# A change to a kernel

A Trainium2 kernel in raw Bass. Each change is traced through the code before it is run; then its result is given, and at the end why.

## The inputs

From the reference program:

~~~python
kernel_name = 'mk_prb_d1_jaxref_r8_d2275f'
_drawn_inputs = setup_inputs
def setup_inputs(seed: int=0):
    np.random.seed(seed)
    _w = jnp.asarray
    def _L0_attn_setup():
        import jax, jax.numpy as jnp
        import numpy as np
        B, S, E, H = (2, 256, 128, 8)
        DH = E // H
        F = DH // 2
        key = jax.random.key(seed)
        ks = jax.random.split(key, 7)
        sc = E ** (-0.5)
        return {'x': jax.random.normal(ks[0], (B, S, E), dtype=jnp.float32), 'Wq': jax.random.normal(ks[1], (E, E), dtype=jnp.float32) * sc, 'Wk': jax.random.normal(ks[2], (E, E), dtype=jnp.float32) * sc, 'Wv': jax.random.normal(ks[3], (E, E), dtype=jnp.float32) * sc, 'norm_w': jnp.ones((H, DH), dtype=jnp.float32), 'Wo': jax.random.normal(ks[4], (E, E), dtype=jnp.float32) * sc, 'bo': jnp.zeros((E,), dtype=jnp.float32), 'diff_weight': jnp.float32(0.2)}
    _L0_attn_in = _L0_attn_setup()
    def _L0_ffn_setup():
        import jax, jax.numpy as jnp
        import numpy as np
        D_MODEL, FF_DIM = (128, 256)
        N_SHARED, N_ROUTED, TOP_K = (1, 8, 2)
        BATCH, SEQ = (2, 256)
        key = jax.random.key(seed)
        ks = jax.random.split(key, 8)
        init = lambda k, shape: jax.random.normal(k, shape, jnp.float32) * 0.02
        x = jax.random.normal(ks[0], (BATCH, SEQ, D_MODEL), jnp.float32)
        Wg = init(ks[1], (D_MODEL, N_ROUTED))
        Ws1 = init(ks[2], (D_MODEL, FF_DIM))
        Ws3 = init(ks[3], (D_MODEL, FF_DIM))
        Ws2 = init(ks[4], (FF_DIM, D_MODEL))
        We1 = init(ks[5], (N_ROUTED, D_MODEL, FF_DIM))
        We3 = init(ks[6], (N_ROUTED, D_MODEL, FF_DIM))
        We2 = init(ks[7], (N_ROUTED, FF_DIM, D_MODEL))
        return {'x': x, 'Wg': Wg, 'Ws1': Ws1, 'Ws3': Ws3, 'Ws2': Ws2, 'We1': We1, 'We3': We3, 'We2': We2}
    _L0_ffn_in = _L0_ffn_setup()
    _d = {'L0_attn_x': _L0_attn_in['x'], 'L0_attn_Wq': _L0_attn_in['Wq'], 'L0_attn_Wk': _L0_attn_in['Wk'], 'L0_attn_Wv': _L0_attn_in['Wv'], 'L0_attn_norm_w': _L0_attn_in['norm_w'], 'L0_attn_Wo': _L0_attn_in['Wo'], 'L0_attn_bo': _L0_attn_in['bo'], 'L0_attn_diff_weight': _L0_attn_in['diff_weight'], 'L0_ffn_Wg': _L0_ffn_in['Wg'], 'L0_ffn_Ws1': _L0_ffn_in['Ws1'], 'L0_ffn_Ws3': _L0_ffn_in['Ws3'], 'L0_ffn_Ws2': _L0_ffn_in['Ws2'], 'L0_ffn_We1': _L0_ffn_in['We1'], 'L0_ffn_We3': _L0_ffn_in['We3'], 'L0_ffn_We2': _L0_ffn_in['We2']}
    _x0 = _d['L0_attn_x']
    _d['L0_attn_x'] = jax.random.normal(jax.random.fold_in(jax.random.key(seed), 1), (8, 512, 128), dtype=_x0.dtype)
    del _x0
    return _d
def setup_inputs(seed=0):
    import zlib
    import numpy as np
    out = dict(_drawn_inputs(seed))
    spreads = {'L0_attn_norm_w': (1.0, 0.2), 'L0_attn_bo': (0.0, 0.1)}
    factors = {'L0_ffn_Wg': 8.0,
     'L0_ffn_Ws1': 8.0,
     'L0_ffn_Ws3': 8.0,
     'L0_ffn_Ws2': 8.0,
     'L0_ffn_We1': 8.0,
     'L0_ffn_We3': 8.0,
     'L0_ffn_We2': 8.0}
    for name, (base, spread) in spreads.items():
        noise = np.random.default_rng([zlib.crc32(name.encode()), seed]).standard_normal(out[name].shape)
        drawn = base * np.exp(spread * noise) if base else spread * noise
        out[name] = jnp.asarray(drawn.astype(out[name].dtype))
    for name, factor in factors.items():
        out[name] = (out[name] * factor).astype(out[name].dtype)
    return out
~~~

## The kernel

This version passes the check below. Parts that the changes do not touch are left out, as marked.

~~~python
import concourse.bass as bass
from concourse import mybir
from contextlib import ExitStack
def differential_attention_moe_block(
    nc: bass.Bass,
    x_in: bass.AP,
    Wq: bass.AP,
    Wk: bass.AP,
    Wv: bass.AP,
    norm_w: bass.AP,
    Wo: bass.AP,
    bo: bass.AP,
# ... lines 13 to 21 left out
):
# ... lines 23 to 28 left out
    BATCH, SEQ, D = x_in.shape
    H, DH = norm_w.shape
    MAPS = 2
    FD = DH // MAPS
    HM = H * MAPS
    E = We1.shape[0]
    FF = We1.shape[2]
    TOPK, SHARED = 2, 1
    P = 128
    QT = SEQ // P
    PARTS = 3
    TERMS = PARTS * PARTS * FD
    ROWS = TERMS + PARTS
# ... lines 42 to 44 left out
    GROUPS = HM // 4
    TILES = HM * QT
    UNITS = HM * QT // 2
    VW = 32
    NP = 8
    NHB = 4
    FC = FF // P
    CH = (E + SHARED) * FC
    RCH = E * FC
# ... lines 54 to 59 stand in the diff
    m_scr = nc.dram_tensor("m_scr", (2, PARTS, HM, SEQ), bf16, kind="Internal").ap()
    w_scr = nc.dram_tensor("w_scr", (2, E * SEQ), f32, kind="Internal").ap()
    ctx = ExitStack()
    with ctx:
        def sb(name, shape, dt=f32):
            return ctx.enter_context(nc.sbuf_tensor(name, shape, dt))
# ... lines 66 to 70 left out
        ident_b = sb("ident_b", [P, P], bf16)
# ... lines 72 to 79 left out
        bos = sb("bos", [P, 1])
# ... lines 81 to 85 left out
        half = sb("half", [P, QT])
        one = sb("one", [P, 1])
        scrap = sb("scrap", [P, 1])
        rank = sb("rank", [P, QT, E])
        xin = sb("xin", [P, QT, D])
        xc = sb("xc", [P, QT, D])
        sq = sb("sq", [P, QT, D])
# ... lines 93 to 97 left out
        qparts = sb("qparts", [P, PARTS, SEQ], bf16)
        kparts = sb("kparts", [P, PARTS, SEQ], bf16)
        ones_b = sb("ones_b", [PARTS, SEQ], bf16)
        qop = [sb(f"qop{i}", [ROWS, HM, SEQ], bf16) for i in range(2)]
        kop = [sb(f"kop{i}", [ROWS, HM, SEQ], bf16) for i in range(2)]
        vop = [sb(f"vop{i}", [P, QT, H, VW]) for i in range(2)]
        rowmax = sb("rowmax", [P, HM, QT])
        mpad = sb("mpad", [P, QT, P], bf16)
        mparts = mpad[:, :, 0:PARTS * HM].rearrange("p t (a m) -> p t a m", a=PARTS)
        mres = sb("mres", [P, QT, 2, HM])
        mrows = sb("mrows", [PARTS * HM, SEQ], bf16)
# ... lines 109 to 125 left out
        qres = probs[:, NP - 2, :]
        kres = probs[:, NP - 1, :]
# ... lines 128 to 132 left out
        yT = nT
        res = sb("res", [P, QT, D])
        w_raw = res
        S = [pb(f"S{i}", [P, 2, SEQ]) for i in range(2)]
        ST = [pb(f"ST{i}", [P, SEQ]) for i in range(3)]
        O = pb("O", [P, SEQ])
        s_wraw, s_small, s_wbig = sem("w_raw_loaded"), sem("small_loaded"), sem("w_big_loaded")
        s_id, s_wT, s_wTc, s_const = sem("ident_set"), sem("wT_ready"), sem("wT_copied"), sem("const_steps")
        s_half, s_pad, s_v0, s_w13, s_kone = sem("half_set"), sem("pad_set"), sem("v_set"), sem("w13_split"), sem("k_ones_set")
# ... lines 142 to 144 left out
        s_q, s_k, s_v, s_g = sem("q_ready"), sem("k_ready"), sem("v_ready"), sem("g_ready")
        s_q1, s_k1, s_vc, s_z = sem("q1_ready"), sem("k1_ready"), sem("v_copied"), sem("z_copied")
        s_qr, s_kr, s_q3, s_k3 = sem("q_res"), sem("k_res"), sem("q_split"), sem("k_split")
        s_qst, s_kst, s_ql, s_kl = sem("q_stored"), sem("k_stored"), [sem("q_loaded0"), sem("q_loaded1")], [sem("k_loaded0"), sem("k_loaded1")]
        s_eg, s_tk, s_rwT, s_rwc = sem("gate_exp"), sem("top_steps"), sem("rwT_ready"), sem("rwT_copied")
        s_rws, s_rwb = sem("rw_stored"), [sem(f"rw_loaded{n}") for n in range(NRW)]
        s_s, s_mx, s_ms, s_mT, s_mc = sem("s_ready"), sem("max_ready"), sem("max_split"), sem("mT_ready"), sem("m_copied")
        s_mst, s_ml = sem("m_stored"), sem("m_loaded")
        s_st, s_p, s_av, s_oe = sem("st_ready"), sem("probs_ready"), sem("av_done"), sem("o_copied")
        s_ot, s_on, s_nT, s_nc = sem("oT_ready"), sem("o_steps"), sem("nT_ready"), sem("nT_copied")
        s_h1, s_h3, s_si, s_hm, s_hw = sem("h1_ready"), sem("h3_ready"), sem("silu_ready"), sem("hid_ready"), sem("hidw_ready")
        s_y, s_wo, s_yc, s_u = sem("down_done"), sem("y_ready"), sem("y_copied"), sem("u_ready")
        s_rs, s_rp = sem("ln_pow"), sem("rms_pow")
        s_rank, s_warm, s_ones = sem("rank_set"), sem("table_warm"), sem("ones_set")
        s_hh, s_hl = sem("hh_ready"), sem("hl_ready")
        s_xr, s_out, s_ost = sem("xres_loaded"), sem("res_ready"), sem("out_stored")
        block = ctx.enter_context(nc.Block())
        def batches(eng, attend, ffn):
            attend(0, 0, more=True, behind=False)
            with eng.Fori(0, BATCH // 2 - 1) as i:
                for par in range(2):
                    ffn(2 * i + par, par, more=True, prep=True)
                    attend(2 * i + par + 1, 1 - par, more=True, behind=True)
            ffn(BATCH - 2, 0, more=True, prep=False)
            attend(BATCH - 1, 1, more=False, behind=True)
            ffn(BATCH - 1, 1, more=False, prep=False)
        @block.sync
        def _(sp):
            sp.dma_start(xin[:, :, :], x_in[0].rearrange("(t p) d -> p t d", p=P)).then_inc(s_xin, 16)
            for j, w in enumerate((Wq, Wk, Wv, Wo)):
                sp.dma_start(w_raw[:, j, :], w).then_inc(s_wraw, 16)
            sp.dma_start(nw_col[:, :], norm_w.rearrange("h (e o) -> (h e) o", o=1)).then_inc(s_small, 16)
            sp.dma_start(bo_col[:, :], bo.rearrange("(d o) -> d o", o=1)).then_inc(s_small, 16)
            sp.dma_start(dw_col[:, :], diff_weight.partition_broadcast(P)).then_inc(s_small, 16)
            sp.dma_start(wg[:, :], Wg).then_inc(s_small, 16)
            sp.dma_start(w2[:, 0, :, :], Ws2.rearrange("(c f) d -> f c d", f=P)).then_inc(s_wbig, 16)
            for c in range(FC):
                sp.dma_start(w2[:, 1:, c, :], We2[:, c * P:(c + 1) * P, :].rearrange("e f d -> f e d"))\
                  .then_inc(s_wbig, 16)
            def load_x(x):
                sp.wait_ge(s_ln, LN_STEPS * (x - 1) + 3)
                sp.dma_start(xin[:, :, :], x_in[x].rearrange("(t p) d -> p t d", p=P)).then_inc(s_xin, 16)
            def lay_qk(x, par):
                sp.wait_ge(s_q3, 3 * x + 3)
                sp.dma_start(q_scr[par].rearrange("a p t -> p a t"), qparts[:, :, :]).then_inc(s_qst, 16)
                sp.wait_ge(s_k3, 3 * x + 3)
                sp.dma_start(k_scr[par, 0:PARTS].rearrange("a p t -> p a t"), kparts[:, :, :]).then_inc(s_kst, 16)
                sp.dma_start(k_scr[par, PARTS:].rearrange("a p t -> p a t"), kparts[:, 0:PARTS - 1, :])\
                  .then_inc(s_kst, 16)
                R = PARTS * FD
                sp.wait_ge(s_qst, 16 * x + 16)
                for r in range(PARTS):
                    sp.dma_start(qop[par][r * R:(r + 1) * R, :, :],
                                 q_scr[par].rearrange("a (f m) t -> (a f) m t", m=HM)).then_inc(s_ql[par], 16)
                sp.wait_ge(s_kst, 32 * x + 32)
                for r in range(PARTS):
# ... lines 201 to 211 stand in the diff
            def load_rw(x, par):
                sp.wait_ge(s_rws, 16 * x + 16)
                sp.wait_ge(s_hw, RCH * x)
                for e in range(NRW):
                    sp.dma_start(rwb[:, e, :], w_scr[par, e * SEQ:(e + 1) * SEQ].partition_broadcast(P))\
                      .then_inc(s_rwb[e], 16)
            def load_res(b):
                sp.dma_start(res[:, :, :], x_in[b].rearrange("(t p) d -> p t d", p=P)).then_inc(s_xr, 16)
            load_x(1)
            sp.wait_ge(s_ones, 1)
            for i in range(2):
                sp.dma_start(kop[i][TERMS:ROWS, :, :], ones_b[:, :].unsqueeze(1).to_broadcast([PARTS, HM, SEQ]))\
# ... lines 224 to 232 stand in the diff
                sp.wait_ge(s_out, b + 1)
                sp.dma_start(out[b].rearrange("(t p) d -> p t d", p=P), res[:, :, :]).then_inc(s_ost, 16)
            def attend(b, par, more, behind):
                if behind:
                    store_out(b - 1)
                    sp.wait_ge(s_ost, 16 * b)
                    load_res(b)
            def ffn(b, par, more, prep):
                if prep:
# ... lines 242 to 248 stand in the diff
                if more:
                    load_rw(b + 1, 1 - par)
            batches(sp, attend, ffn)
            store_out(BATCH - 1)
            sp.wait_ge(s_ost, 16 * BATCH)
        @block.gpsimd
        def _(gp):
            nc.gpsimd.memset(half[:, :], -0.5).then_inc(s_half, 1)
            nc.gpsimd.memset(one[:, :], 1.0).then_inc(s_half, 1)
            nc.gpsimd.memset(ident[:, :], 0.0).then_inc(s_id, 1)
            nc.gpsimd.memset(ident_b[:, :], 0.0).then_inc(s_id, 1)
            gp.wait_ge(s_id, 2)
            for m in (ident, ident_b):
                nc.gpsimd.affine_select(out=m[:, :], in_=m[:, :], compare_op=ALU.not_equal, fill=1.0, base=0,
                                        pattern=[[-1, P]], channel_multiplier=1).then_inc(s_id, 1)
            def split(x, n, s_res, s_parts, parts, r):
                if n == 0:
                    gp.wait_ge(s_res, x + 1)
                    nc.gpsimd.tensor_tensor(parts[:, 1, :], r, ones, ALU.mult).then_inc(s_parts, 1)
# ... lines 268 to 270 left out
                if n == 2:
                    gp.wait_ge(s_parts, 3 * x + 2)
                    nc.gpsimd.tensor_tensor(parts[:, 2, :], r, ones, ALU.mult).then_inc(s_parts, 1)
            def split_q(x, n):
                split(x, n, s_qr, s_q3, qparts, qres)
            def split_k(x, n):
                split(x, n, s_kr, s_k3, kparts, kres)
            def split_x(x, par):
                gp.wait_ge(s_xTc, x + 1)
                nc.gpsimd.tensor_tensor(xh[par][:, :], xT[:, :], ones, ALU.mult).then_inc(s_xs, 1)
# ... lines 281 to 289 left out
            def norm_pow(x):
                gp.wait_ge(s_ln, LN_STEPS * x + 6)
                nc.gpsimd.tensor_tensor(ln_s[:, 4, :], ln_s[:, 3, :], half[:, :], ALU.pow).then_inc(s_rs, 1)
            def rms_pow(b):
                gp.wait_ge(s_on, OE_STEPS * b + 4 * QT + 3)
                nc.gpsimd.tensor_tensor(o_st[:, 0, :], o_st[:, 1, :], half[:, :], ALU.pow).then_inc(s_rp, 1)
# ... lines 296 to 303 left out
            nc.gpsimd.memset(mpad[:, :, :], 0.0).then_inc(s_pad, 1)
# ... lines 305 to 332 left out
            def ffn(b, par, more, prep):
                for c in range(CH):
# ... lines 335 to 338 left out
                    if c >= SHARED * FC:
# ... lines 340 to 342 left out
                        gp.wait_ge(s_hm, CH * b + c + 1)
                        nc.gpsimd.tensor_tensor(hid[:, c % NHB, :], hid[:, c % NHB, :], rwb[:, e % NRW, :],
                                                ALU.mult).then_inc(s_hw, 1)
# ... lines 346 to 349 left out
                if prep:
                    gp.wait_ge(s_h3, CH * (b + 1))
# ... lines 352 to 354 left out
        def _(act):
            def copy_xT(x):
                act.wait_ge(s_xT, x + 1)
                if x is not 0:
                    act.wait_ge(s_xs, 2 * x)
                    act.wait_ge(s_g, x)
                nc.scalar.activation(xT[:, :], ST[1][:, :], ACT.Copy).then_inc(s_xTc, 1)
            def copy_q(x):
                act.wait_ge(s_q, x + 1)
                if x is not 0:
                    act.wait_ge(s_qst, 16 * x)
                nc.scalar.activation(qparts[:, 0, :], ST[2][:, :], ACT.Copy).then_inc(s_q1, 1)
            def copy_k(x):
                act.wait_ge(s_k, x + 1)
                if x is not 0:
                    act.wait_ge(s_kst, 32 * x)
                nc.scalar.activation(kparts[:, 0, :], ST[0][:, :], ACT.Copy).then_inc(s_k1, 1)
            def copy_v(x, par):
                act.wait_ge(s_v, x + 1)
                nc.scalar.activation(vop[par][:, :, :, 0:DH],
                                     ST[1][:, :].rearrange("p (t h e) -> p t h e", t=QT, h=H),
                                     ACT.Copy).then_inc(s_vc, 1)
            def copy_z(x, bank):
                act.wait_ge(s_g, x + 1)
                nc.scalar.activation(zg[:, :, :].rearrange("p t e -> p (t e)"), ST[bank][:, 0:QT * E], ACT.Copy)\
                   .then_inc(s_z, 1)
            def gate_exp(x):
                act.wait_ge(s_z, x + 1)
                act.wait_ge(s_tk, TOP_STEPS * x)
                nc.scalar.activation(eg[:, :, :], zg[:, :, :], ACT.Exp, scale=-1.0).then_inc(s_eg, 1)
            def copy_rwT(x, bank=0):
# ... lines 386 to 395 stand in the diff
                nc.scalar.activation(wqkvT[:, j, :].rearrange("p (f m) -> p m f", m=HM),
                                     ST[0][:, j * P:(j + 1) * P].rearrange("p (m f) -> p m f", m=HM),
                                     ACT.Copy).then_inc(s_wTc, 1)
            nc.scalar.activation(wqkvT[:, 2, :], ST[0][:, 2 * P:3 * P], ACT.Copy).then_inc(s_wTc, 1)
            copy_xT(0)
# ... lines 401 to 403 left out
            copy_v(0, 0)
            copy_z(0, 2)
            gate_exp(0)
            copy_xT(1)
            copy_q(1)
# ... lines 409 to 432 stand in the diff
            def round_hid(b, c):
                if c < SHARED * FC:
                    act.wait_ge(s_hm, CH * b + c + 1)
                else:
                    act.wait_ge(s_hw, RCH * b + c - SHARED * FC + 1)
                if c >= 2:
                    act.wait_ge(s_y, CH * b + c - 1)
                nc.scalar.activation(hh[:, c % 2, :], hid[:, c % NHB, :], ACT.Copy).then_inc(s_hh, 1)
            def load_rw(b, par, e):
                act.wait_ge(s_hw, RCH * b + (e - NRW + 1) * FC)
                act.dma_start(rwb[:, e % NRW, :], w_scr[par, e * SEQ:(e + 1) * SEQ].partition_broadcast(P))\
                   .then_inc(s_rwb[e % NRW], 16)
            def ffn(b, par, more, prep):
                for c in range(CH):
                    if c >= 2:
                        round_hid(b, c - 2)
                    act.wait_ge(s_h1, CH * b + c + 1)
                    if c >= 2:
                        act.wait_ge(s_hm, CH * b + c - 1)
                    nc.scalar.activation(sil[:, c % 2, :], S[c % 2][:, 0, :], ACT.Silu).then_inc(s_si, 1)
                    e = c // 2 - SHARED + 2
                    if c % 2 == 0 and NRW <= e < E:
                        load_rw(b, par, e)
# ... lines 456 to 462 stand in the diff
                        if c == 6:
                            copy_q(b + 2)
                        if c == 7:
                            copy_k(b + 2)
                        if c == 9:
                            copy_v(b + 2, par)
                        if c == 11:
                            copy_z(b + 2, 1)
                    if c == 15:
                        act.wait_ge(s_nT, b + 1)
# ... lines 473 to 481 stand in the diff
            V = nc.vector
            def step(ins, s, n):
                ins.then_inc(s, 1)
                dve.wait_ge(s, n)
            def per_tile(col, width):
                return col.unsqueeze(2).to_broadcast([P, col.shape[1], width])
            def chained(makes, s, at, waits):
                def link(n, make):
                    def run():
                        if n:
                            dve.wait_ge(s, at + n)
                        if n in waits:
                            waits[n]()
                        make().then_inc(s, 1)
                    return run
                return [link(n, make) for n, make in enumerate(makes)]
            def norm_steps(x, first=False):
                def loaded():
                    dve.wait_ge(s_xin, 16 * x + 16)
                def free():
                    if not first:
# ... lines 503 to 505 left out
                return chained([
                    lambda: V.reduce_sum(ln_s[:, 0, :], xin[:, :, :], AX),
                    lambda: V.tensor_scalar(ln_s[:, 1, :], ln_s[:, 0, :], -1.0 / D, None, ALU.mult),
                    lambda: V.tensor_tensor(xc[:, :, :], xin[:, :, :], per_tile(ln_s[:, 1, :], D), ALU.add),
                    lambda: V.tensor_tensor(sq[:, :, :], xc[:, :, :], xc[:, :, :], ALU.mult),
                    lambda: V.reduce_sum(ln_s[:, 2, :], sq[:, :, :], AX),
                    lambda: V.tensor_scalar(ln_s[:, 3, :], ln_s[:, 2, :], 1.0 / D, LN_EPS, ALU.mult, ALU.add),
                    lambda: V.tensor_tensor(xn[:, :, :], xc[:, :, :], per_tile(ln_s[:, 4, :], D), ALU.mult),
                ], s_ln, LN_STEPS * x, {0: loaded, 2: free, 6: rooted})
            def residue(x, s_first, s_done, s_parts, parts, r, bank):
                dve.wait_ge(s_first, x + 1)
                if x is not 0:
                    dve.wait_ge(s_parts, 3 * x)
                V.tensor_tensor(r, ST[bank][:, :], parts[:, 0, :], ALU.subtract).then_inc(s_done, 1)
            def top_steps(x):
                at = TOP_STEPS * x
                T = [tk[:, n, :, :] for n in range(9)]
                C = [tks[:, n, :] for n in range(8)]
                def st(n, make):
                    def run():
                        if n == 1:
                            dve.wait_ge(s_eg, x + 1)
                        else:
                            dve.wait_ge(s_tk, at + n - 1)
                        if n == TOP_STEPS and x is not 0:
                            dve.wait_ge(s_rwT, x)
                        make().then_inc(s_tk, 1)
                    return run
                tt, ts = V.tensor_tensor, V.tensor_scalar
                gate, eq, cand, hot1, rest, hot2, hot, kept = T[0], T[1], T[2], T[3], T[4], T[5], T[6], T[7]
                makes = [
                    lambda: ts(T[8], eg[:, :, :], 1.0, None, ALU.add),
# ... lines 538 to 540 left out
                    lambda: tt(cand, eq, rank[:, :, :], ALU.mult),
                    lambda: V.reduce_max(C[1], cand, AX),
                    lambda: tt(hot1, cand, per_tile(C[1], E), ALU.is_equal),
                    lambda: V.scalar_tensor_tensor(out=rest, in0=hot1, scalar=-2.0, in1=gate, op0=ALU.mult, op1=ALU.add),
                    lambda: V.reduce_max(C[2], rest, AX),
                    lambda: tt(eq, rest, per_tile(C[2], E), ALU.is_ge),
                    lambda: tt(cand, eq, rank[:, :, :], ALU.mult),
                    lambda: V.reduce_max(C[3], cand, AX),
                    lambda: tt(hot2, cand, per_tile(C[3], E), ALU.is_equal),
                    lambda: tt(hot, hot1, hot2, ALU.add),
                    lambda: tt(kept, hot, gate, ALU.mult),
                    lambda: tt(C[4], C[0], C[2], ALU.add),
                    lambda: ts(C[5], C[4], float(SHARED + TOPK), None, ALU.mult),
                    lambda: V.reciprocal(C[6], C[5]),
                    lambda: tt(rw[:, :, :], kept, per_tile(C[6], E), ALU.mult),
                ]
                return [st(n + 1, m) for n, m in enumerate(makes)]
# ... lines 558 to 576 stand in the diff
            dve.wait_ge(s_small, 64)
            step(V.tensor_scalar(omd[:, :], dw_col[:, :], -1.0, 1.0, ALU.mult, ALU.add), s_const, 1)
            step(V.tensor_scalar(ndw[:, :], dw_col[:, :], -1.0, None, ALU.mult), s_const, 2)
            step(V.tensor_tensor(wos[:, :], nw_col[:, :], omd[:, :], ALU.mult), s_const, 3)
            step(V.tensor_tensor(bos[:, :], bo_col[:, :], omd[:, :], ALU.mult), s_const, 4)
            dve.wait_ge(s_wTc, 3)
            V.tensor_scalar(woT[:, :], ST[0][:, 3 * P:4 * P], wos[:, 0:1], None, ALU.mult).then_inc(s_woT, 1)
            norm1 = norm_steps(1)
            for run in norm1[:3]:
                run()
            residue(0, s_q1, s_qr, s_q3, qparts, qres, 2)
            residue(0, s_k1, s_kr, s_k3, kparts, kres, 0)
            for n, part in ((1, 1), (3, 2)):
                dve.wait_ge(s_kr if n == 1 else s_k3, 1 if n == 1 else 2)
                V.tensor_copy(kparts[:, part, :], kres).then_inc(s_k3, 1)
                if n == 1:
                    dve.wait_ge(s_k3, 1)
# ... lines 594 to 611 stand in the diff
                V.tensor_tensor(res[:, :, :].rearrange("p t d -> p (t d)"), O[:, :],
                                res[:, :, :].rearrange("p t d -> p (t d)"), ALU.add).then_inc(s_out, 1)
            def attend(b, par, more, behind):
                if more:
                    top = top_steps(b + 1)
                    for u in range(UNITS):
                        row_max(b + 1, u)
                        if behind and u == 1:
                            residual(b - 1)
                        if 4 <= u < 4 + TOP_STEPS:
                            top[u - 4]()
                elif behind:
                    residual(b - 1)
            def unpack_o(b, t):
                o = ST[(2, 0)[t % 2]][:, :].rearrange("p (m c) -> p m c", m=HM)
                second = o_inv[:, :].rearrange("p (h i) -> p h i", i=MAPS)[:, :, 1:2]
                both = o_sc[:, :, :].rearrange("p (h i) e -> p h i e", i=MAPS)
                return [
                    lambda: V.reciprocal(o_inv[:, :].unsqueeze(2), o[:, :, DH:DH + 1]),
                    lambda: V.tensor_scalar(second, second, ndw[:, 0:1], None, ALU.mult),
                    lambda: V.tensor_tensor(o_sc[:, :, :], o[:, :, 0:DH], per_tile(o_inv[:, :], DH), ALU.mult),
                    lambda: V.tensor_tensor(o_n[:, t, :].rearrange("p (h e) -> p h e", h=H), both[:, :, 0, :],
                                            both[:, :, 1, :], ALU.add),
                ]
            def o_steps(b):
                def transposed(t):
                    return lambda: dve.wait_ge(s_ot, QT * b + t + 1)
                def rooted():
                    dve.wait_ge(s_rp, b + 1)
                waits = {4 * t: transposed(t) for t in range(QT)}
                waits[4 * QT + 3] = rooted
                return chained([make for t in range(QT) for make in unpack_o(b, t)] + [
                    lambda: V.tensor_tensor(sq[:, :, :], o_n[:, :, :], o_n[:, :, :], ALU.mult),
                    lambda: V.reduce_sum(o_st[:, 0, :], sq[:, :, :], AX),
                    lambda: V.tensor_scalar(o_st[:, 1, :], o_st[:, 0, :], 1.0 / D, RMS_EPS, ALU.mult, ALU.add),
                    lambda: V.tensor_tensor(o_n[:, :, :], o_n[:, :, :], per_tile(o_st[:, 0, :], D), ALU.mult),
# ... lines 648 to 654 left out
            def rest_hid(b, c):
                dve.wait_ge(s_hh, CH * b + c + 1)
                if c >= 2:
                    dve.wait_ge(s_y, CH * b + c - 1)
                V.tensor_tensor(hl[:, c % 2, :], hid[:, c % NHB, :], hh[:, c % 2, :].bitcast(f32), ALU.subtract)\
                 .then_inc(s_hl, 1)
            def ffn(b, par, more, prep):
# ... lines 662 to 668 stand in the diff
                    dve.wait_ge(s_si, CH * b + c + 1)
                    dve.wait_ge(s_h3, CH * b + c + 1)
                    V.tensor_tensor(hid[:, c % NHB, :], S[c % 2][:, 1, :], sil[:, c % 2, :], ALU.mult)\
                     .then_inc(s_hm, 1)
                    for chain, n in SIDE.get(c, ()):
                        if chain == "o":
                            o[n]()
                        elif prep:
                            norm[n]()
                    if prep and c == 7:
                        residue(b + 2, s_q1, s_qr, s_q3, qparts, qres, 2)
                    if prep and c == 8:
                        residue(b + 2, s_k1, s_kr, s_k3, kparts, kres, 0)
                rest_hid(b, CH - 2)
                rest_hid(b, CH - 1)
# ... lines 684 to 686 left out
        def _(pe):
            mm, tr = nc.tensor.matmul, nc.tensor.transpose
            def tiles_T(dst, src, idn, s):
                for t in range(QT):
                    last = tr(dst[:, t * P:(t + 1) * P], src(t), idn)
                last.then_inc(s, 1)
            def do_xT(x, bank):
                pe.wait_ge(s_ln, LN_STEPS * x + LN_STEPS)
                tiles_T(ST[bank][:, :], lambda t: xn[:, t, :], ident[:, :], s_xT)
            def project(x, j, bank, s):
                pe.wait_ge(s_xTc, x + 1)
                mm(ST[bank][:, :], wqkvT[:, j, :], xT[:, :], start=True, stop=True).then_inc(s, 1)
            def do_v(x, bank):
                for t in range(QT):
                    last = mm(ST[bank][:, t * P:(t + 1) * P], xT[:, t * P:(t + 1) * P], wqkvT[:, 2, :],
                              start=True, stop=True)
                last.then_inc(s_v, 1)
            def do_g(x, bank):
                for t in range(QT):
                    last = mm(ST[bank][:, t * E:(t + 1) * E], xT[:, t * P:(t + 1) * P], wg[:, :],
                              start=True, stop=True)
                last.then_inc(s_g, 1)
# ... lines 709 to 717 stand in the diff
                t = u % 2 * 2 + half
                ins = mm(S[u % 2][:, half, :], qop[par][0:TERMS, u // 2, t * P:(t + 1) * P],
                         kop[par][0:TERMS, u // 2, :], start=True, stop=True)
                if half == 1:
                    ins.then_inc(s_s, 1)
            pe.wait_ge(s_id, 4)
            pe.wait_ge(s_wraw, 64)
            for j in range(4):
                last = tr(ST[0][:, j * P:(j + 1) * P], w_raw[:, j, :], ident[:, :])
            last.then_inc(s_wT, 1)
            do_xT(0, 1)
            pe.wait_ge(s_wTc, 3)
            project(0, 0, 2, s_q)
            pe.wait_ge(s_woT, 1)
            project(0, 1, 0, s_k)
            do_v(0, 1)
# ... lines 734 to 792 stand in the diff
                            s = 4 * (quad - 1) + j
                            pe.wait_ge(s_p, TILES * b + s + 1)
                            mm(O[VW * j:VW * (j + 1), :], vop[par][:, t, (4 * g + j) // MAPS, :],
                               probs[:, s % NP, :], start=(t == 0), stop=(t == QT - 1),
                               tile_position=(0, VW * j)).then_inc(s_av, 1)
            def do_oT(b, t, bank):
                for g in range(GROUPS):
                    last = tr(ST[bank][:, g * P:(g + 1) * P], oT[:, g, t * P:(t + 1) * P], ident[:, :])
                last.then_inc(s_ot, 1)
            def down(b, c):
                pe.wait_ge(s_hl, CH * b + c + 1)
                wh, wl = w2h[:, c // FC, c % FC, :], w2l[:, c // FC, c % FC, :]
                mm(O[:, :], wh, hh[:, c % 2, :], start=(c == 0), stop=False)
                mm(O[:, :], wh, hl[:, c % 2, :], start=False, stop=False)
# ... lines 807 to 819 stand in the diff
                        at = slice(side * FF + c % FC * P, side * FF + c % FC * P + P)
                        dst = S[c % 2][:, side, :]
                        mm(dst, w13h[:, c // FC, at], xh[par][:, :], start=True, stop=False)
                        mm(dst, w13h[:, c // FC, at], xl[par][:, :], start=False, stop=False)
                        mm(dst, w13l[:, c // FC, at], xh[par][:, :], start=False, stop=True).then_inc(s, 1)
                    if c >= LAG:
                        down(b, c - LAG)
# ... lines 827 to 835 stand in the diff
                        do_oT(b, 1, 0)
# ... lines 837 to 843 stand in the diff
                            project(x, 0, 2, s_q)
                        if c == 7:
                            pe.wait_ge(s_on, OE_STEPS * b + 8)
                            project(x, 1, 0, s_k)
                        if c == 9:
                            do_v(x, 1)
                        if c == 11:
                            pe.wait_ge(s_vc, x + 1)
                            do_g(x, 1)
                    if c == 8:
                        pe.wait_ge(s_on, OE_STEPS * b + 4)
                        if prep:
                            pe.wait_ge(s_qr, b + 3)
                        do_oT(b, 2, 2)
                    if c == 10:
                        pe.wait_ge(s_on, OE_STEPS * b + 8)
                        if prep:
                            pe.wait_ge(s_kr, b + 3)
                        do_oT(b, 3, 0)
                    if c == 15:
# ... lines 864 to 869 stand in the diff
            batches(pe, attend, ffn)
            finish(BATCH - 1)
_INS = ['L0_attn_x', 'L0_attn_Wq', 'L0_attn_Wk', 'L0_attn_Wv', 'L0_attn_norm_w', 'L0_attn_Wo', 'L0_attn_bo',
        'L0_attn_diff_weight', 'L0_ffn_Wg', 'L0_ffn_Ws1', 'L0_ffn_Ws3', 'L0_ffn_Ws2', 'L0_ffn_We1', 'L0_ffn_We3',
        'L0_ffn_We2']
# ... lines 875 to 891 left out
~~~

## The check

Each version is built for the chip and then run in the instruction-level simulator with its race detector on. The run must end, and the outputs must be finite and agree with the reference within bounds. A version can fail by a data race, a semaphore race, a deadlock, NaN or inf, wrong values, a read of memory that it has not written, or a refusal by the build. The simulator fills memory that was never written with NaN and refuses most reads of bytes that still belong to an earlier tile. The race detector takes semaphore waits and drains, with what follows from them, as order. Queue order serves between TensorE's matmuls and transposes, except in the row-tile case below; on another engine it does not order a compute instruction's write after an earlier compute instruction's read, whatever the distance. It also counts as data races, when nothing orders them, two engines on one PSUM bank and 32-partition quadrant, reads included; two matmuls from different row tiles of one tiling mode into one bank and quadrant; and two Pool instructions in which different Q7 cores both read or both write the same 16 partitions, the cores being counted from each operand's start partition. A wait on an engine's compute instruction covers its earlier compute instructions. Most reads of SBUF or PSUM bytes last written under another tensor's name are refused, padding included.

## Change 1, to the kernel above

~~~diff
--- before.py
+++ after.py
@@ -54,6 +54,7 @@
     NRW = 4
     NWB = 2
     LAG = 3
+    EARLY = HM // 2
     LN_STEPS, TOP_STEPS, MS_STEPS, OE_STEPS = 7, 19, 5, 4 * QT + 4
     q_scr = nc.dram_tensor("q_scr", (2, PARTS, P, SEQ), bf16, kind="Internal").ap()
     k_scr = nc.dram_tensor("k_scr", (2, 2 * PARTS - 1, P, SEQ), bf16, kind="Internal").ap()
@@ -201,11 +202,11 @@
                     sp.dma_start(kop[par][r * R:(r + 1) * R, :, :],
                                  k_scr[par, r:r + PARTS].rearrange("a (f m) t -> (a f) m t", m=HM))\
                       .then_inc(s_kl[par], 16)
-            def lay_m(x, par):
-                sp.wait_ge(s_mc, x + 1)
+            def lay_m(n, par, m0=0, m1=HM):
+                sp.wait_ge(s_mc, n + 1)
                 sp.dma_start(m_scr[par].rearrange("a m t -> (a m) t"), mrows[:, :]).then_inc(s_mst, 16)
-                sp.wait_ge(s_mst, 16 * x + 16)
-                sp.dma_start(qop[par][TERMS:ROWS, :, :], m_scr[par]).then_inc(s_ml, 16)
+                sp.wait_ge(s_mst, 16 * n + 16)
+                sp.dma_start(qop[par][TERMS:ROWS, m0:m1, :], m_scr[par, :, m0:m1, :]).then_inc(s_ml, 16)
             def store_rw(x, par):
                 sp.wait_ge(s_rwc, x + 1)
                 sp.dma_start(w_scr[par].rearrange("(e t) -> e t", e=E), rwT[:, :]).then_inc(s_rws, 16)
@@ -224,9 +225,10 @@
                   .then_inc(s_kone, 16)
             lay_qk(0, 0)
             lay_qk(1, 1)
-            lay_m(0, 0)
             store_rw(0, 0)
             load_rw(0, 0)
+            lay_m(0, 0, 0, EARLY)
+            lay_m(1, 0, EARLY, HM)
             sp.wait_ge(s_wT, 1)
             load_res(0)
             def store_out(b):
@@ -242,7 +244,7 @@
                     load_x(b + 2)
                 if more:
                     store_rw(b + 1, 1 - par)
-                    lay_m(b + 1, 1 - par)
+                    lay_m(b + 2, 1 - par)
                 if prep:
                     sp.wait_ge(s_st, TILES * (b + 1))
                     lay_qk(b + 2, par)
@@ -386,10 +388,11 @@
                 act.wait_ge(s_rwT, x + 1)
                 act.wait_ge(s_rws, 16 * x)
                 nc.scalar.activation(rwT[:, :], ST[bank][0:E, :], ACT.Copy).then_inc(s_rwc, 1)
-            def copy_m(x, bank):
-                act.wait_ge(s_mT, x + 1)
-                act.wait_ge(s_mst, 16 * x)
-                nc.scalar.activation(mrows[:, :], ST[bank][0:PARTS * HM, 0:SEQ // 2].bitcast(bf16), ACT.Copy)\
+            def copy_m(n, bank, first=False):
+                act.wait_ge(s_mT, n + 1)
+                if not first:
+                    act.wait_ge(s_mst, 16 * n)
+                nc.scalar.activation(mrows[:, :], bank[0:PARTS * HM, 0:SEQ // 2].bitcast(bf16), ACT.Copy)\
                    .then_inc(s_mc, 1)
             act.wait_ge(s_wT, 1)
             for j in range(2):
@@ -409,24 +412,33 @@
             copy_k(1)
             copy_v(1, 1)
             copy_z(1, 2)
-            copy_m(0, 0)
             copy_rwT(0, 1)
+            copy_m(0, ST[0], first=True)
             def warm(func):
                 nc.scalar.activation(scrap[:, :], bos[:, 0:1], func).then_inc(s_warm, 1)
             def attend(b, par, more, behind):
                 if not behind:
                     act.wait_ge(s_w2s, 3)
                 for s in range(TILES):
+                    if behind and s < 2:
+                        act.wait_ge(s_hl, CH * b - 1 + s)
                     act.wait_ge(s_st, TILES * b + s + 1)
                     if s >= NP:
                         act.wait_ge(s_av, TILES * b + s - NP + 1)
                     nc.scalar.activation(probs[:, s % NP, :], ST[s % 3][:, :], ACT.Exp, scale=SCALE).then_inc(s_p, 1)
                     if more and s == 2:
                         gate_exp(b + 1)
-                    if s % 16 == 5 and s > 16:
+                    if behind and s == 1:
+                        copy_y(b - 1)
+                    if not behind and s == 3:
+                        copy_m(1, O)
+                    if s % 16 == 4 and s > 16:
                         copy_o(b, s // 16 - 1)
+                warm(ACT.Silu)
                 copy_o(b, GROUPS - 1)
-                warm(ACT.Silu)
+            def copy_y(b):
+                act.wait_ge(s_wo, b + 1)
+                nc.scalar.activation(yT[:, :], O[:, :], ACT.Identity, bias=bos[:, 0:1]).then_inc(s_yc, 1)
             def copy_o(b, g):
                 act.wait_ge(s_av, TILES * b + 16 * (g + 1))
                 nc.scalar.activation(oT[:, g, :], O[:, :], ACT.Copy).then_inc(s_oe, 1)
@@ -456,7 +468,7 @@
                     if more and c == 0:
                         copy_rwT(b + 1)
                     if more and c == 2:
-                        copy_m(b + 1, 1)
+                        copy_m(b + 2, ST[1])
                     if prep:
                         if c == 5:
                             copy_xT(b + 2)
@@ -473,9 +485,10 @@
                         nc.scalar.activation(nT[:, :], ST[2][:, :], ACT.Copy).then_inc(s_nc, 1)
                 round_hid(b, CH - 2)
                 round_hid(b, CH - 1)
-                warm(ACT.Exp)
-                act.wait_ge(s_wo, b + 1)
-                nc.scalar.activation(yT[:, :], O[:, :], ACT.Identity, bias=bos[:, 0:1]).then_inc(s_yc, 1)
+                if more:
+                    warm(ACT.Exp)
+                else:
+                    copy_y(b)
             batches(act, attend, ffn)
         @block.vector
         def _(dve):
@@ -558,19 +571,23 @@
             def row_max(x, u):
                 dve.wait_ge(s_s, UNITS * x + u + 1)
                 V.reduce_max(rowmax[:, u // 2, u % 2 * 2:u % 2 * 2 + 2], S[u % 2][:, :, :], AX).then_inc(s_mx, 1)
-            def split_max(x):
-                at = MS_STEPS * x
-                if x is 0:
-                    dve.wait_ge(s_pad, 1)
-                dve.wait_ge(s_mx, UNITS * (x + 1))
-                if x is not 0:
-                    dve.wait_ge(s_mT, x)
-                m = rowmax[:, :, :].rearrange("p m t -> p t m")
-                step(V.tensor_scalar(mparts[:, :, 0, :], m, -1.0, None, ALU.mult), s_ms, at + 1)
-                step(V.tensor_tensor(mres[:, :, 0, :], m, mparts[:, :, 0, :], ALU.add), s_ms, at + 2)
-                step(V.tensor_scalar(mparts[:, :, 1, :], mres[:, :, 0, :], -1.0, None, ALU.mult), s_ms, at + 3)
-                step(V.tensor_tensor(mres[:, :, 1, :], mres[:, :, 0, :], mparts[:, :, 1, :], ALU.add), s_ms, at + 4)
-                step(V.tensor_scalar(mparts[:, :, 2, :], mres[:, :, 1, :], -1.0, None, ALU.mult), s_ms, at + 5)
+            def split_max(n, x, m0=0, m1=HM, first=False):
+                def reduced():
+                    if first:
+                        dve.wait_ge(s_pad, 1)
+                    else:
+                        dve.wait_ge(s_mT, n)
+                    dve.wait_ge(s_mx, UNITS * x + 2 * m1)
+                m = rowmax[:, m0:m1, :].rearrange("p m t -> p t m")
+                part = [mparts[:, :, a, m0:m1] for a in range(PARTS)]
+                left = [mres[:, :, a, m0:m1] for a in range(PARTS - 1)]
+                return chained([
+                    lambda: V.tensor_scalar(part[0], m, -1.0, None, ALU.mult),
+                    lambda: V.tensor_tensor(left[0], m, part[0], ALU.add),
+                    lambda: V.tensor_scalar(part[1], left[0], -1.0, None, ALU.mult),
+                    lambda: V.tensor_tensor(left[1], left[0], part[1], ALU.add),
+                    lambda: V.tensor_scalar(part[2], left[1], -1.0, None, ALU.mult),
+                ], s_ms, MS_STEPS * n, {0: reduced})
             V.memset(ones_b[:, :], 1.0).then_inc(s_ones, 1)
             for run in norm_steps(0, first=True):
                 run()
@@ -594,18 +611,24 @@
                     V.tensor_tensor(kres, kres, kparts[:, 1, :], ALU.subtract).then_inc(s_k3, 1)
             for run in norm1[3:]:
                 run()
-            residue(1, s_q1, s_qr, s_q3, qparts, qres, 2)
-            residue(1, s_k1, s_kr, s_k3, kparts, kres, 0)
             for e in range(E):
                 last = V.memset(rank[:, :, e:e + 1], float(E - e))
             last.then_inc(s_rank, 1)
             dve.wait_ge(s_rank, 1)
             top = top_steps(0)
+            early = split_max(0, 0, 0, EARLY, first=True)
             for u in range(UNITS):
                 row_max(0, u)
                 if u < TOP_STEPS:
                     top[u]()
-            split_max(0)
+                if u == 5:
+                    residue(1, s_q1, s_qr, s_q3, qparts, qres, 2)
+                if u == 7:
+                    residue(1, s_k1, s_kr, s_k3, kparts, kres, 0)
+                if 0 <= u - 2 * EARLY - 2 < MS_STEPS:
+                    early[u - 2 * EARLY - 2]()
+            for run in split_max(1, 0, EARLY, HM):
+                run()
             def residual(b):
                 dve.wait_ge(s_u, b + 1)
                 dve.wait_ge(s_xr, 16 * b + 16)
@@ -662,7 +685,8 @@
                 norm = norm_steps(b + 2) if prep else None
                 o = o_steps(b)
                 if more:
-                    split_max(b + 1)
+                    for run in split_max(b + 2, b + 1):
+                        run()
                 for c in range(CH):
                     if c >= 2:
                         rest_hid(b, c - 2)
@@ -709,9 +733,9 @@
             def do_rwT(x, bank=0):
                 pe.wait_ge(s_tk, TOP_STEPS * x + TOP_STEPS)
                 tiles_T(ST[bank][0:E, :], lambda t: rw[:, t, :], ident[:, :], s_rwT)
-            def do_mT(x, bank):
-                pe.wait_ge(s_ms, MS_STEPS * x + MS_STEPS)
-                tiles_T(ST[bank][:, 0:SEQ // 2].bitcast(bf16), lambda t: mpad[:, t, :], ident_b[:, :], s_mT)
+            def do_mT(n, bank):
+                pe.wait_ge(s_ms, MS_STEPS * n + MS_STEPS)
+                tiles_T(bank[:, 0:SEQ // 2].bitcast(bf16), lambda t: mpad[:, t, :], ident_b[:, :], s_mT)
             def score_unit(x, par, u, half):
                 if half == 0 and u >= 2:
                     pe.wait_ge(s_mx, UNITS * x + u - 1)
@@ -734,59 +758,77 @@
             pe.wait_ge(s_small, 64)
             pe.wait_ge(s_qr, 1)
             do_g(0, 2)
-            pe.wait_ge(s_vc, 1)
-            do_xT(1, 1)
-            pe.wait_ge(s_z, 1)
-            project(1, 0, 2, s_q)
-            pe.wait_ge(s_kr, 1)
-            project(1, 1, 0, s_k)
-            do_v(1, 1)
-            pe.wait_ge(s_qr, 2)
-            do_g(1, 2)
             pe.wait_ge(s_ql[0], 48)
             pe.wait_ge(s_kl[0], 48)
             for u in range(UNITS):
                 for half in range(2):
                     score_unit(0, 0, u, half)
-            pe.wait_ge(s_kr, 2)
-            do_mT(0, 0)
-            pe.wait_ge(s_vc, 2)
-            do_rwT(0, 1)
+                if u == 1:
+                    pe.wait_ge(s_vc, 1)
+                    do_xT(1, 1)
+                if u == 3:
+                    pe.wait_ge(s_z, 1)
+                    project(1, 0, 2, s_q)
+                if u == 5:
+                    pe.wait_ge(s_kr, 1)
+                    project(1, 1, 0, s_k)
+                if u == 7:
+                    do_v(1, 1)
+                if u == 9:
+                    pe.wait_ge(s_qr, 2)
+                    do_g(1, 2)
+                if u == TOP_STEPS + 2:
+                    pe.wait_ge(s_vc, 2)
+                    do_rwT(0, 1)
+                if u == 2 * EARLY + MS_STEPS + 3:
+                    pe.wait_ge(s_kr, 2)
+                    do_mT(0, ST[0])
             def finish(b):
                 pe.wait_ge(s_yc, b + 1)
                 tiles_T(O[:, :], lambda t: yT[:, t * P:(t + 1) * P], ident[:, :], s_u)
+            def score_tile(b, par, s, more):
+                if s == 0:
+                    pe.wait_ge(s_rwc, b + 1)
+                if s == 0 and more:
+                    pe.wait_ge(s_vc, b + 2)
+                    pe.wait_ge(s_z, b + 2)
+                if s >= 3:
+                    pe.wait_ge(s_p, TILES * b + s - 2)
+                m, t = s // (4 * QT) * 4 + s % 4, s // 4 % QT
+                mm(ST[s % 3][:, :], kop[par][:, m, t * P:(t + 1) * P], qop[par][:, m, :],
+                   start=True, stop=True).then_inc(s_st, 1)
+                if more:
+                    score_unit(b + 1, 1 - par, s // 2, s % 2)
+            def start_attend(b, par, more, behind, s):
+                if s == 0:
+                    pe.wait_ge(s_kone, 32)
+                    pe.wait_ge(s_ml, 16 * b + (32 if behind else 16))
+                    if more:
+                        pe.wait_ge(s_ql[1 - par], 24 * (b + par) + 48)
+                        pe.wait_ge(s_kl[1 - par], 24 * (b + par) + 48)
+                score_tile(b, par, s, more)
             def attend(b, par, more, behind):
+                pe.wait_ge(s_vc, b + 1)
                 if not behind:
-                    pe.wait_ge(s_kone, 32)
-                pe.wait_ge(s_ml, 16 * b + 16)
-                pe.wait_ge(s_vc, b + 1)
-                if more:
-                    pe.wait_ge(s_ql[1 - par], 24 * (b + par) + 48)
-                    pe.wait_ge(s_kl[1 - par], 24 * (b + par) + 48)
+                    for s in range(3):
+                        start_attend(b, par, more, behind, s)
                 for quad in range(GROUPS * QT + 1):
                     if quad < GROUPS * QT:
-                        g, t = divmod(quad, QT)
-                        for j in range(4):
-                            s = 4 * quad + j
-                            if s == 0:
-                                pe.wait_ge(s_mc, b + 1)
-                                pe.wait_ge(s_rwc, b + 1)
-                                if more:
-                                    pe.wait_ge(s_vc, b + 2)
-                                    pe.wait_ge(s_z, b + 2)
+                        for s in range(4 * quad, 4 * quad + 4):
+                            if not behind and s == EARLY * QT:
+                                pe.wait_ge(s_ml, 32)
                             if s >= 3:
-                                pe.wait_ge(s_p, TILES * b + s - 2)
-                            m = 4 * g + j
-                            mm(ST[s % 3][:, :], kop[par][:, m, t * P:(t + 1) * P], qop[par][:, m, :],
-                               start=True, stop=True).then_inc(s_st, 1)
-                            if more:
-                                score_unit(b + 1, 1 - par, 2 * quad + j // 2, j % 2)
+                                score_tile(b, par, s, more)
+                    if quad == 0 and not behind:
+                        do_mT(1, O)
                     if quad == 0 and behind:
                         finish(b - 1)
                     if quad:
                         g, t = divmod(quad - 1, QT)
                         if quad == 1 and behind:
                             pe.wait_ge(s_out, b)
+                        if quad == 1 and not behind:
+                            pe.wait_ge(s_mc, 2)
                         if t == 0 and g:
                             pe.wait_ge(s_oe, GROUPS * b + g)
                         for j in range(4):
@@ -807,13 +849,12 @@
                 mm(O[:, :], wl, hh[:, c % 2, :], start=False, stop=False).then_inc(s_y, 1)
             def ffn(b, par, more, prep):
                 pe.wait_ge(s_p, TILES * (b + 1))
-                pe.wait_ge(s_oe, GROUPS * (b + 1))
                 pe.wait_ge(s_xs, 2 * b + 2)
-                if more:
-                    pe.wait_ge(s_mx, UNITS * (b + 2))
                 pe.wait_ge(s_w13, 2 * (E + SHARED))
                 pe.wait_ge(s_w2s, 3)
                 for c in range(CH):
+                    if more and c < 2:
+                        pe.wait_ge(s_mx, UNITS * (b + 2) - 1 + c)
                     if c >= 2:
                         pe.wait_ge(s_hm, CH * b + c - 1)
                     for side, s in ((0, s_h1), (1, s_h3)):
@@ -827,9 +868,10 @@
                     if more and c == 0:
                         do_rwT(b + 1)
                     if c == 1:
+                        pe.wait_ge(s_oe, GROUPS * (b + 1))
                         do_oT(b, 0, 2)
                     if more and c == 2:
-                        do_mT(b + 1, 1)
+                        do_mT(b + 2, ST[1])
                     if c == 3:
                         if more:
                             pe.wait_ge(s_rwc, b + 2)
@@ -837,7 +879,7 @@
                     if prep:
                         x = b + 2
                         if c == 5:
-                            pe.wait_ge(s_mc, b + 2)
+                            pe.wait_ge(s_mc, b + 3)
                             do_xT(x, 1)
                         if c == 6:
                             pe.wait_ge(s_on, OE_STEPS * b + 4)
@@ -864,6 +906,14 @@
                         pe.wait_ge(s_on, OE_STEPS * (b + 1))
                         tiles_T(ST[2][:, :], lambda t: o_n[:, t, :], ident[:, :], s_nT)
                 for c in range(CH - LAG, CH):
+                    if more:
+                        s = c - CH + LAG
+                        if s < 2 and prep:
+                            pe.wait_ge(s_hm, CH * (b + 1) - 1)
+                        if s == 2:
+                            pe.wait_ge(s_nc, b + 1)
+                            pe.wait_ge(s_hm, CH * (b + 1))
+                        start_attend(b + 1, 1 - par, prep, True, s)
                     down(b, c)
                 pe.wait_ge(s_nc, b + 1)
                 mm(O[:, :], woT[:, :], nT[:, :], start=False, stop=True).then_inc(s_wo, 1)
~~~

### Trace

**Step 1. The hunks, in order.**
- `EARLY = 8` is added.
- SP: `lay_m(n, par, m0, m1)` writes the whole of `m_scr[par]`, then loads a slice of heads into `qop[par][72:75]`. Semaphores `s_mc`, `s_mst`, `s_ml`. Batch 0 uses n = 0 and 1; batch x uses n = x + 1.
- SP prologue: `store_rw`/`load_rw` come first, then two `lay_m`. In `ffn` n becomes b+2.
- ACT: `copy_m` takes a bank (`ST[0]`, `O`, `ST[1]`); `copy_y` moves from the end of `ffn` into `attend`; new `s_hl` waits; `copy_o` comes one tile earlier.
- DVE: `split_max` becomes a chain over a head range; `residue(1, ...)` and the early split move into the `row_max(0, u)` loop.
- PE prologue: batch 1's projections, `do_rwT(0)` and `do_mT(0)` move into the unit loop.
- PE `attend`: `score_tile` and `start_attend`; `do_mT(1, O)` after quad 0; the `s_mc, b + 1` wait is dropped.
- PE `ffn`: the `s_mx` wait is split over c = 0 and 1, the `s_oe` wait moves to c = 1, and the first three tiles of the next attend go before the last `down` calls.

**Step 2. Counts of n.** `start_attend` waits `s_ml` for 16 when b = 0, which is n = 0. For b = 1 it waits for 48, and n = 2 ends at 48. At b = 7 it waits for 144, and n = 8 ends at 144. Tile s = 32 has m = 8, and `pe.wait_ge(s_ml, 32)` stands before it. Tiles 0 to 31 use heads 0 to 7, loaded by n = 0. The counts agree.

**Step 3. `m_scr[0]` written twice.** Could `lay_m(1)` overwrite heads 0 to 7 while the first load still reads them? Its write waits for `s_mc` 2, which needs `do_mT(1, O)`. PE issues that after `start_attend` s = 0, which waited for `s_ml` 16, the full increment of that load. This is ordered.

**Step 4. Early split.** `early[0]` runs at u = 18 with waits `s_pad` 1 and `s_mx` 16, covering heads 0 to 7 (units 0 to 15). Columns 8 to 15 of each part are zeros from the memset, so `do_mT(0)` reads written bytes. n = 1 waits for `s_mT` 1 before it rewrites `mpad`, and for `s_mx` 32. The last reader of `rowmax` is chain link 1, and link 2 waits for it, so later `row_max` writes are safe. The load into rows 72 to 74 of `qop[0]` runs beside units that read rows 0 to 71: disjoint.

**Step 5. Can the prologue deadlock?** PE after u = 1 needs `s_vc` 1 and `s_ln` 14; DVE finishes `norm1` before its loop. After u = 3, `project(1, 0, 2)` needs `s_z` 1 and `s_xTc` 2. DVE's `residue` at u = 5 needs `copy_q(1)`, which PE fed after u = 3. The k residue at u = 7 needs the projection issued after u = 5. `do_g` after u = 9 needs `s_qr` 2. `do_rwT` after u = 21 needs 19 top steps, done by DVE u = 18; `do_mT(0)` after u = 24 needs `s_ms` 5, done by DVE u = 22. No cycle shows. GpSimd's order for batch 1's splits is in lines left out.

**Step 6. ST banks at the start of attend(0).** `ST[0]` was last read by `copy_m(0)`. The dropped `s_mc` wait is replaced by `s_ml` 16, which follows from `s_mc` 1. `ST[1]` is covered by `s_rwc` 1 and `ST[2]` by `s_z` 2.

**Step 7. S banks at the start of attend(0).** `score_unit` waits only `if half == 0 and u >= 2`. Units 0 and 1 of a batch therefore rely on an outside wait for the previous readers of `S[0]` and `S[1]`. In the old code the prologue ran `do_mT(0, 0)` after unit 31, with `pe.wait_ge(s_ms, 5)`. That was reached only after DVE's `dve.wait_ge(s_mx, 32)`, so all row maxima were finished. Now `do_mT(0)` is issued after u = 24 and `s_ms` 5 comes from DVE at u = 22.

By hand: PE at u = 30 waits `s_mx` 29 and at u = 31 waits `s_mx` 30, so `row_max(0, 29)` is the latest known to be done. Unit 30 is written to `S[0]` and unit 31 to `S[1]`. Then comes `attend(0)`: `s_vc` 1, `s_kone` 32, `s_ml` 16, `s_ql[1]` 48, `s_kl[1]` 48, `s_rwc` 1, `s_vc` 2, `s_z` 2. The matmul into `ST[0]` follows, then `score_unit(1, 1, 0, 0)` writes `S[0][:, 0, :]`.

**Step 8. Does one of those waits imply `s_mx` 31?** `s_ml` 16 comes from `copy_m(0)`, from `do_mT(0)`, from DVE u = 22. `s_ql[1]` and `s_kl[1]` come from residues at DVE u = 5 and 7 and their splits. `s_rwc` comes from `s_tk` 19 at DVE u = 18. `s_vc` and `s_z` come from PE after u = 7 and 9. `s_kone` comes from the ones memset. None follows `row_max(0, 30)`, which reads both halves of `S[0]`. At s = 2, `score_unit(1, 1, 1, 0)` meets `row_max(0, 31)` on `S[1]` likewise. `do_mT(1, O)`, whose `s_ms` 10 would imply `s_mx` 32, is issued only after s = 3. The first `s_p` wait is also at s = 3. PE's write and DVE's read of one bank are unordered, which the Trainium skill on PSUM calls a collision unless it is guarded by semaphore.

**Step 9. Same banks in later batches.** In `ffn`, c = 0 waits `s_mx` 32(b+2) − 1 for `S[0]`, and c = 1 waits the full count for `S[1]`. In the tail, s = 0 and 1 reuse `S[0]`, last read by DVE at c = 16. With prep, `s_hm` 18(b+1) − 1 covers that; s = 2 waits for 18(b+1) for `S[1]`. The handover from prologue to attend(0) is the one without a guard.

**Step 10. O.** `copy_m(1, O)` is waited for by `s_mc` 2 before the first AV matmul. `copy_y` is followed by `finish`, which waits `s_yc`, and then by `s_out`. These are ordered.

**Step 11. Weighing.** The missing order between `row_max(0, 30)` and `score_unit(1, 1, 0, 0)` does not depend on timing for a detector that goes by waits. It is met at the start of attend(0), before any output. Values would probably be right, since the DMA round trip delays PE. The forecast is a data race on `S[0]`, then on `S[1]`.

Verdict before the run: it fails with a data race (chance of passing: 4 in 100).

### Result

The version failed with a data race.

~~~text
PsumBankConflict: PSUM bank conflict (core 0): PE WRITE(S0) and the earlier DVE READ(S0) both use PSUM bank 0, partitions 0-31, and nothing orders them: the earlier instruction is DVE instruction #90 and engine PE is only synchronized with DVE instructions through #89.
Prior Instruction I-2693 : DVE TensorReduce wait:S[s_ready]>=31 out=[dt.float32@rowmax_set+60:[[64, 128], [1, 2]]] in=[dt.float32@S0_set:[[1024, 128], [512, 2], [1, 512]]] op=AluOpType.max axis=AxisListType.X  update:S[max_ready]++1
Current Instruction I-4345 :  PE Matmult out=[dt.float32@S0_set:[[1024, 128], [1, 512]]] in=[dt.bfloat16@kop1_set:[[8192, 72], [1, 512]], dt.bfloat16@qop1_set:[[8192, 72], [1, 128]]] start_tensor_calc=True stop_tensor_calc=True tile_size=(128, 128) tile_position=(0, 0) 
~~~

## Trying a fix

Steps 7 and 8 found this fault: DVE I-2693, waiting `s_ready` 31, is `row_max(0, 30)`, and PE I-4345 is `score_unit(1, 1, 0, 0)` on S0. PE lacks DVE #90, so `max_ready` 31 must precede tile 0, and 32 must precede tile 2.

~~~diff
--- before.py
+++ after.py
@@ -812,4 +812,6 @@
                 if not behind:
                     for s in range(3):
+                        if s % 2 == 0:
+                            pe.wait_ge(s_mx, UNITS * (b + 1) - 1 + s // 2)
                         start_attend(b, par, more, behind, s)
                 for quad in range(GROUPS * QT + 1):
~~~

Counts 31 and 32 order the last reads of `S[0]` and `S[1]` before batch 1's units 0 and 1. DVE needs only `s_s` 31 and 32 for them, issued in the prologue, so no cycle appears. `row_max(1, 0)` raises the count to 33 only after `split_max(1, 0, EARLY, HM)` has waited for 32. Later batches have guards. GpSimd's left-out order and faults hidden behind the early stop remain the risk. Chance of passing: 83 in 100.

The patched version passed the check.

The run confirms that waits for 31 and 32 close both pairs; the patched version was not run on a chip. It cures the fault and keeps the whole change. "`max_ready` 31 must precede tile 0" is too strict: the count has to precede the unit's write to S, and the ST matmuls of tiles 0 and 2 need no such wait. A wait placed just before `score_unit` in `score_tile` would not hold its own tile's ST matmul. "DVE needs only `s_s` 31 and 32" omits the waits of `residue`, `top` and `early` queued ahead.

## Why change 1 failed

Two engines on one PSUM bank and 32-partition quadrant need an order between them: the rule is in the check and on the Trainium skill's PSUM page. Before the change, `do_mT(0, 0)` followed unit 31 and gave it, through `dve.wait_ge(s_mx, UNITS * (x + 1))`. By that page the chip does not arbitrate: an overlap raises `PSUM_COLLISION` and can corrupt the read. Whether the two overlap in time was not run.

The trace in hindsight. Steps 7 and 8 decided it: the moved `do_mT(0)` no longer implies `s_mx` 32, and no other wait ahead of the write replaces it. The second pair, `row_max(0, 31)` against unit 1 on `S[1]`, is not in the message; the patched version covers it with its second wait. Step 5 rested partly on GpSimd lines left out, and the patched version, which keeps that prologue order, settles its deadlock doubt. Step 11's "Values would probably be right, since the DMA round trip delays PE" is a guess that no run shows.

To carry over. When an instruction is moved ahead of the end of a loop that reuses buffers, list what its wait implied for the last reads of those buffers. Check that the next writer of each buffer, especially one whose first units skip the wait, is still ordered after that buffer's last read by some wait ahead of its write.
